# A change to a kernel

A Trainium2 kernel in raw Bass. Each change is traced through the code before it is run; then its result is given, and at the end why.

## The kernel

This version passes the check below. Parts that the changes do not touch are left out, as marked.

~~~python
from contextlib import ExitStack
from itertools import count, islice
import concourse.bass as bass
from concourse import mybir
import numpy as np
F32 = mybir.dt.float32
BF16 = mybir.dt.bfloat16
F16 = mybir.dt.float16
I32 = mybir.dt.int32
U8 = mybir.dt.uint8
ACT = mybir.ActivationFunctionType
ALU = mybir.AluOpType
AX_X = mybir.AxisListType.X
T = 64
C = 128
H = 16
DH = C // H
G = 4
HG = H // G
KEYS = 6272
CTX = 96
KT_TILES = KEYS // 128
CHUNK = 512
CHUNKS = -(-KEYS // CHUNK)
SUPER = 896
SUPERS = KEYS // SUPER
TPS = SUPER // 128
HALF = SUPER // 2
E = 8
# ... lines 30 to 35 left out
LN_EPS = 1e-5
SCALE = DH ** -0.5
# ... lines 38 to 43 stand in the diff
EARLY1 = [4, 2, 4, 2, 0]
EARLY3 = [2, 1, 1, 0, 4, 0, 2, 2, 2]
MAX_SUPERS = [3, 2, 2]
BIAS_ROW = 4096.0
QUERY_GAIN = 2.0 ** 9
# ... lines 49 to 90 left out
SMALL = ["consts", "l0x", "l0a", "l0f", "l1x", "l1a", "l1f", "l2x", "l2a", "l2f", "l3x", "l3a", "l3f"]
def width(pack):
    return sum(cols for _, _, cols in PACKS[pack])
def column(pack, name):
    at = 0
    for n, rows, cols in PACKS[pack]:
# ... lines 97 to 102 left out
        self.sem, self.base, self.order, self.sent = sem, 0, [], 0
    def stage(self, *names):
        assert self.sent == len(self.order), self.order[self.sent:]
        self.base += len(self.order)
        self.order, self.sent = list(names), 0
    def mark(self, name):
        assert self.order[self.sent] == name, (self.order[self.sent], name)
        self.sent += 1
        return self.sem, 1
    def at(self, name):
        return self.sem, self.base + self.order.index(name) + 1
class Chain:
    def __init__(self, engine, sem):
        self.engine, self.sem, self.n = engine, sem, 0
    def __call__(self, ins):
        self.n += 1
        ins.then_inc(self.sem, 1)
        self.engine.wait_ge(self.sem, self.n)
def spread(ap, axis, shape):
    return ap.unsqueeze(axis).to_broadcast(shape)
class Memory:
    def __init__(self, nc, ctx, dram):
        self.nc, self.ctx, self.dram = nc, ctx, dram
        def sb(name, shape, dt=F32):
            return ctx.enter_context(nc.sbuf_tensor(name, shape, dt))
        self.sem = lambda name: ctx.enter_context(nc.semaphore(name))
        self.homes = {}
        self.psum = ctx.enter_context(nc.psum_tensor("psum", [128, 8, 512], F32))
        self.x = sb("x", [T, C])
        self.wide = sb("wide", [128, 2 * KEYS])
        self.ctx_t = sb("ctx_t", [CTX + 2, KEYS])
        self.ring = sb("ring", [128, KT_TILES * CTX])
        self.values = sb("values", [128, KT_TILES * TILE_VALUES + 32 - PAIR])
        self.value_pairs = self.values[:, 0:KT_TILES * TILE_VALUES].rearrange("p (n r) -> p n r", r=PAIR)
        self.experts = sb("experts", [128, width("experts3")])
        self.ctx_top = sb("ctx_top", [CTX + 1, SUPERS + 1])
        self.rows = sb("rows", [T, width("rows")])
        self.packs = {}
# ... lines 141 to 150 left out
        self.ones = sb("ones", [128, 128])
        self.kernel_reversed = sb("kernel_reversed", [C, T])
        self.xn = sb("xn", [T, C])
        self.stats = sb("stats", [T, 6])
# ... lines 155 to 161 stand in the diff
        self.pool_done = Events(self.sem("pool_done"))
        self.ones_row = self.sem("ones_row")
# ... lines 164 to 169 left out
    def w(self, pack, name):
        at, rows, cols = column(pack, name)
        return self.packs[pack][0:rows, at:at + cols]
    def row(self, name):
        at, _, cols = column("rows", name)
        return self.rows[:, at:at + cols]
# ... lines 176 to 179 left out
def dve_moments(mem, source, event, slot=0):
    nc, step = mem.nc, mem.dve_step
# ... lines 182 to 188 left out
def dve_normalised(mem, out, source, when):
    mem.nc.vector.wait_ge(*mem.pool_done.at(when))
    return mem.nc.vector.tensor_scalar(out, source, mem.moments[:, 0:1], mem.rstd[:, 1:2],
                                       ALU.subtract, ALU.mult)
def load_context(mem, sp):
# ... lines 194 to 201 stand in the diff
    pool.memset(mem.value_pairs[:, :, 2 * DH:PAIR], 1.0).then_inc(event, 1)
class EarlyValues:
    def __init__(self, mem, pack):
        self.mem, self.pack = mem, pack
        self.projected, self.copied = mem.sem(f"{pack}_early_projected"), mem.sem(f"{pack}_early_copied")
        self.units_projected = self.units_copied = 0
    def tiles(self, unit):
        first = unit // 2 * TPS + unit % 2 * 4
        tiles = range(first, first + (3 if unit % 2 else 4))
        return tiles, self.mem.psum[:, 5 + unit % 2, 0:len(tiles) * C]
    def pe(self, pe, count):
        for unit in range(self.units_projected, self.units_projected + count):
# ... lines 214 to 220 stand in the diff
                last = self.mem.nc.tensor.matmul(
                    bank[:, i * C:(i + 1) * C], self.mem.ctx_t[0:CTX + 1, t * 128:(t + 1) * 128],
# ... lines 223 to 225 left out
    def act(self, act, count):
        for unit in range(self.units_copied, self.units_copied + count):
            tiles, bank = self.tiles(unit)
            act.wait_ge(self.projected, unit + 1)
            self.mem.nc.scalar.activation(
                self.mem.value_pairs[:, tiles[0] * PAIRS:(tiles[-1] + 1) * PAIRS, 0:2 * DH],
                bank.rearrange("p (n r) -> p n r", r=2 * DH), ACT.Identity).then_inc(self.copied, 1)
        self.units_copied += count
def load_pack(mem, sp, pack):
    sp.dma_start(mem.packs[pack][:, :], mem.dram[pack]).then_inc(mem.loaded[pack], 16)
def load_later(mem, sp):
    for pack in ["l0a", "l0f"]:
        load_pack(mem, sp, pack)
    sp.dma_start(mem.experts[:, 0:width("experts0")], mem.dram["experts0"]).then_inc(mem.loaded["experts0"], 16)
    for pack in ["l1x", "l1a", "l1f", "l3f"]:
        load_pack(mem, sp, pack)
def stage_load(mem):
    nc, dram = mem.nc, mem.dram
    constants_set = mem.sem("constants_set")
    with nc.Block(no_gpsimd_drain=True) as block:
# ... lines 246 to 252 stand in the diff
                .then_inc(mem.loaded["rows_first"], 16)
            load_context(mem, sp)
        @block.vector
# ... lines 256 to 262 stand in the diff
    step = mem.dve_step
    pack = "l0x"
    ps = mem.psum
    ident = mem.w("consts", "ident")
    four_heads = mem.w("consts", "four_heads")
    NUMERATOR_BANK, DEN_BANK, Y_BANK, O_BANK = 1, 2, 0, 3
    RING, PROBS = 2, 4
    HALVES = 2 * SUPERS
# ... lines 271 to 291 stand in the diff
    parts_of_keys = mem.experts[:, 0:KEYS].bitcast(F16).rearrange("p (u n k) -> p u n k", u=SUPERS, n=2)
    probs = mem.ring[:, 0:PROBS * H * T].rearrange("p (b n) -> p b n", b=PROBS)
# ... lines 294 to 296 left out
    with ExitStack() as local:
        def sb(name, shape, dt=F32):
            return local.enter_context(nc.sbuf_tensor(f"{pack}_{name}", shape, dt))
        keys_abs = sb("keys_abs", [CTX + 1, C])
        key_gain, exp_gain = sb("key_gain", [C, 1]), sb("exp_gain", [C, 1])
        bound, power, inverse = sb("bound", [C, 1]), sb("power", [C, 1]), sb("inverse", [C, 1])
        zeros16 = sb("zeros16", [1, 4 * T], BF16)
        xnT = sb("xnT", [C, T])
        QT = sb("QT", [C, T])
        Qbd = sb("Qbd", [C, HG, T])
        Q_high, Q_low = sb("Q_high", [C, HG * T], F16), sb("Q_low", [C, HG * T], F16)
        Q_stack = sb("Q_stack", [C, G, HG * T], F16)
        OT = sb("OT", [C, 2, T])
        weighed, rden = sb("weighed", [C, 2, 2, T]), sb("rden", [C, 2, T])
        residual = sb("residual", [T, C])
# ... lines 312 to 317 stand in the diff
            @block.sync
            def _(sp):
                sp.dma_start(mem.packs["consts"][:, CONSTS_FIRST:], mem.dram["consts"][:, CONSTS_FIRST:])\
                    .then_inc(mem.loaded["consts"], 16)
# ... lines 322 to 336 stand in the diff
            def _(pe):
                def keys(n):
                    if n >= 2:
                        pe.wait_ge(low_ready, n - 1)
                        pe.wait_ge(squares_ready, n - 1)
                    nc.tensor.matmul(ps[:, 1 + n % 2, 0:HALF], mem.w(pack, "Wk"),
                                     mem.ctx_t[0:CTX + 1, n * HALF:(n + 1) * HALF], start=True, stop=True)\
                        .then_inc(keys_projected, 1)
                def values(u):
                    if u >= 2:
                        pe.wait_ge(values_copied, u - 1)
                    for j in range(TPS):
                        key = u * SUPER + j * 128
                        last = nc.tensor.matmul(ps[:, 4 + 2 * (u % 2) + j // 4, (j % 4) * C:(j % 4 + 1) * C],
                                                mem.ctx_t[0:CTX + 1, key:key + 128], mem.w(pack, "Wv"),
                                                start=True, stop=True)
                    last.then_inc(values_projected, 1)
# ... lines 354 to 402 stand in the diff
                        last = nc.tensor.matmul(ps[:, 4 + pair + g // 2, (g % 2) * 256:(g % 2 + 1) * 256],
                                                stack[0:STACK, u, g, j * 128:(j + 1) * 128],
                                                Q_stack[0:STACK, g, :], start=True, stop=True)
                    last.then_inc(scores_ready, 1)
                def weigh(t):
                    pe.wait_ge(probs_ready, t + 1)
                    for pair in range(PAIRS):
                        quarter, half, at = pair % 4, pair // 4, t * TILE_VALUES + pair * PAIR
                        last = nc.tensor.matmul(
                            ps[32 * quarter:32 * quarter + 32, O_BANK, 128 * half:128 * half + 128],
                            mem.values[:, at:at + 32], probs[:, t % PROBS, 2 * T * pair:2 * T * (pair + 1)],
                            start=False, stop=t == KT_TILES - 1 and half == 1)
                    last.then_inc(pv_done, 1)
# ... lines 416 to 425 stand in the diff
                for t in range(0, KT_TILES, 2):
                    pair = range(t, min(t + 2, KT_TILES))
# ... lines 428 to 434 stand in the diff
                pe.wait_ge(*dve_done.at("weighed"))
                for a in range(2):
                    nc.tensor.matmul(ps[:, DEN_BANK, 0:2 * T], own_sum[:, a, :], weighed[:, a, :, :],
                                     start=a == 0, stop=a == 1)
                for a in range(2):
# ... lines 440 to 445 stand in the diff
                                            stop=b == 1)
                last.then_inc(*pe_done.mark("projected"))
            @block.scalar
            def _(act):
                def square(n):
                    u, half = n // 2, slice((n % 2) * HALF, (n % 2 + 1) * HALF)
# ... lines 452 to 456 left out
                def high(n):
                    u, half = n // 2, slice((n % 2) * HALF, (n % 2 + 1) * HALF)
                    nc.scalar.activation(parts_of_keys[:, u, 0, half], ps[:, 1 + n % 2, 0:HALF], ACT.Identity,
                                         scale=key_gain[:, :]).then_inc(high_ready, 1)
                def copy_values(u):
                    bank = 4 + 2 * (u % 2)
                    act.wait_ge(values_projected, u + 1)
                    nc.scalar.activation(mem.value_pairs[:, u * TPS * PAIRS:(u + 1) * TPS * PAIRS, 0:2 * DH],
# ... lines 465 to 483 stand in the diff
                        act.wait_ge(scales_ready, u + 1)
# ... lines 485 to 490 left out
                    if j in (3, 5) and u + AHEAD < SUPERS:
# ... lines 492 to 507 stand in the diff
            @block.vector
            def _(dve):
                v = nc.vector
                def high(n):
                    u, half = n // 2, slice((n % 2) * HALF, (n % 2 + 1) * HALF)
                    dve.wait_ge(squares_ready, n + 1)
                    v.tensor_scalar(parts_of_keys[:, u, 0, half], ps[:, 1 + n % 2, 0:HALF], key_gain[:, :], None,
                                    ALU.mult).then_inc(high_ready, 1)
                def low(n):
                    u, half = n // 2, slice((n % 2) * HALF, (n % 2 + 1) * HALF)
                    dve.wait_ge(high_ready, n + 1)
# ... lines 519 to 528 stand in the diff
                                    ALU.mult).then_inc(scales_ready, 1)
                def context_top(piece):
                    dve.wait_ge(mem.loaded[f"ctx{piece}"], 16)
                    for u in range(*CTX_PIECES[piece]):
                        ins = v.tensor_reduce(mem.ctx_top[:, u:u + 1], mem.ctx_t[0:CTX + 1, u * SUPER:(u + 1) * SUPER],
                                              AX_X, ALU.max, apply_absolute_value=True)
                    return ins
                dve.wait_ge(mem.loaded["x"], 16)
                dve_moments(mem, mem.x[:, :], "var")
                v.memset(zeros16[:, :], 0.0)
                dve.wait_ge(mem.loaded[pack], 16)
# ... lines 540 to 607 stand in the diff
                    .then_inc(*dve_done.mark("weighed"))
# ... lines 609 to 621 left out
def stage_long_attention(mem, level):
    nc = mem.nc
    pe_done, act_done, dve_done, pool_done = mem.pe_done, mem.act_done, mem.dve_done, mem.pool_done
    step = mem.dve_step
    pack = f"l{level}x"
    ps = mem.psum
    ident = mem.w("consts", "ident")
    four_heads = mem.w("consts", "four_heads")
# ... lines 630 to 632 left out
    HALVES = 2 * SUPERS
    STACK = 98
    BATCHES = [(0, 2), (2, 4), (4, 6), (6, 7)]
    PER_BATCH = 13
    N_CHUNKS = len(MAX_SUPERS)
# ... lines 638 to 640 left out
    first = [(n, s) for n in range(2 * MAX_SUPERS[0]) for s in range(2)]
# ... lines 642 to 659 left out
    def sem(name):
        return mem.sem(f"{pack}_{name}")
    keys_projected, high_ready, low_ready = sem("keys_projected"), sem("high_ready"), sem("low_ready")
    stacked = [sem(f"stacked{b}") for b in range(len(BATCHES))]
# ... lines 664 to 671 left out
    def stacked_with(u):
        return stacked[next(b for b, (lo, hi) in enumerate(BATCHES) if lo <= u < hi)], 16 * PER_BATCH
# ... lines 674 to 677 left out
    stack = mem.wide[:, :].bitcast(F16).rearrange("p (u g k) -> p u g k", u=SUPERS, g=G)
    parts_of_keys = mem.experts[:, 0:KEYS].bitcast(F16).rearrange("p (u n k) -> p u n k", u=SUPERS, n=2)
# ... lines 680 to 686 left out
    with ExitStack() as local:
        def sb(name, shape, dt=F32):
            return local.enter_context(nc.sbuf_tensor(f"{pack}_{name}", shape, dt))
        key_gain, query_gain = sb("key_gain", [C, 1]), sb("query_gain", [C, 1])
        exp_gain, gain = sb("exp_gain", [C, 1]), sb("gain", [C, 1])
        power, inverse = sb("power", [C, 1]), sb("inverse", [C, 1])
        q_top, q_top1 = sb("q_top", [C, 1]), sb("q_top1", [1, 1])
        spare = mem.experts[:, KEYS:KEYS + 12 * T]
        keys_abs = spare[0:CTX + 1, 10 * T:12 * T]
        xnT, QT = spare[:, 0:T], spare[:, T:2 * T]
        Qbd = spare[:, 2 * T:6 * T].rearrange("p (h t) -> p h t", t=T)
        Q_high, Q_low = spare[:, 6 * T:8 * T].bitcast(F16), spare[:, 8 * T:10 * T].bitcast(F16)
        Q_stack = sb("Q_stack", [STACK, N_CHUNKS, G, HG * T], F16)
# ... lines 700 to 709 left out
        weighed, rden = sb("weighed", [C, 2, 2, T]), sb("rden", [C, 2, T])
        residual = sb("residual", [T, C])
        with nc.Block(no_gpsimd_drain=True) as block:
            @block.sync
            def _(sp):
                for b, (lo, hi) in enumerate(BATCHES):
                    sp.wait_ge(high_ready, 2 * hi)
                    sp.wait_ge(low_ready, 2 * hi)
                    for g in range(G):
                        for block_row, part in enumerate([0, 1, 0]):
                            sp.dma_start(stack[32 * block_row:32 * block_row + 32, lo:hi, g, :],
                                         parts_of_keys[32 * g:32 * g + 32, lo:hi, part, :]).then_inc(stacked[b], 16)
# ... lines 722 to 769 left out
                nc.tensor.transpose(ps[0:C, 0, 0:T], mem.xn[:, :], ident[0:T, 0:T]).then_inc(*pe_done.mark("xnT"))
                project_more(1)
                pe.wait_ge(*dve_done.at("xnT"))
                nc.tensor.matmul(ps[0:C, 0, 256:320], mem.w(pack, "Wq"), xnT[:, :], start=True, stop=True)\
# ... lines 774 to 909 left out
            def _(pool):
                pool_rstd(mem, "var", "rstd")
# ... lines 912 to 953 left out
                v.tensor_copy(xnT[:, :], ps[0:C, 0, 0:T]).then_inc(*dve_done.mark("xnT"))
# ... lines 955 to 1076 left out
                    v.tensor_copy(gathered, last_sums).then_inc(*dve_done.mark("weighed"))
# ... lines 1078 to 1085 left out
def stage_rwkv(mem):
    nc = mem.nc
    pe_done, act_done, dve_done, pool_done = mem.pe_done, mem.act_done, mem.dve_done, mem.pool_done
    step = mem.dve_step
    ps = mem.psum
    ident = mem.w("consts", "ident")
# ... lines 1092 to 1096 left out
    def w(name):
        return mem.w("l0a", name)
    with ExitStack() as local:
        def sb(name, shape, dt=F32):
            return local.enter_context(nc.sbuf_tensor("l0a_" + name, shape, dt))
# ... lines 1102 to 1170 left out
            def _(pool):
                pool_rstd(mem, "var", "rstd")
                pool_rstd(mem, "a_var", "a_rstd")
                pool_rstd(mem, "c_var", "c_rstd")
# ... lines 1175 to 1251 left out
        self.mem, self.name, self.n, self.chunks, self.function = mem, name, experts, hidden // C, function
# ... lines 1253 to 1265 left out
        lo, hi = b * self.per_bank, min(self.n, (b + 1) * self.per_bank)
# ... lines 1267 to 1279 left out
        mem, nc = self.mem, self.mem.nc
# ... lines 1281 to 1286 left out
        mem, nc, w = self.mem, self.mem.nc, self.chunks
# ... lines 1288 to 1311 left out
        mem, v = self.mem, self.mem.nc.vector
# ... lines 1313 to 1326 left out
        mem, v, ch = self.mem, self.mem.nc.vector, self.chunks
# ... lines 1328 to 1339 left out
        mem = self.mem
# ... lines 1341 to 1343 left out
    v, step = mem.nc.vector, mem.dve_step
# ... lines 1345 to 1352 left out
    v, step = mem.nc.vector, mem.dve_step
# ... lines 1354 to 1357 left out
def stage_topk_experts(mem, level):
    nc = mem.nc
    pe_done, act_done, dve_done, pool_done = mem.pe_done, mem.act_done, mem.dve_done, mem.pool_done
    step = mem.dve_step
    name = f"l{level}f"
    n_experts = E + (level == 3)
    ps = mem.psum
# ... lines 1365 to 1371 left out
    with ExitStack() as local:
        def sb(label, shape, dt=F32):
            return local.enter_context(nc.sbuf_tensor(f"{name}_{label}", shape, dt))
        experts = Experts(mem, sb, name, n_experts, HID, ACT.Gelu_apprx_tanh, (w1, w2))
        xnT = sb("xnT", [C, T])
        scores, top, total = sb("scores", [T, E]), sb("top", [T, 1]), sb("total", [T, 1])
        padded, work, best, mask = sb("padded", [T, 16]), sb("work", [T, 16]), sb("best", [T, 8]), sb("mask", [T, E])
# ... lines 1379 to 1393 left out
            def _(act):
                act.wait_ge(*dve_done.at("scores"))
                nc.scalar.activation(padded[:, 0:E], scores[:, :], ACT.Exp).then_inc(*act_done.mark("exp"))
                experts.act_hidden(act)
            @block.gpsimd
            def _(pool):
                pool_rstd(mem, "var", "rstd")
# ... lines 1401 to 1407 left out
                v.tensor_copy(xnT[:, :], ps[0:C, 0, 0:T]).then_inc(*dve_done.mark("xnT"))
# ... lines 1409 to 1431 left out
    DVE = ["Qbd", "less_max", "probs", "PT", "OT"]
    def __init__(self, mem, sb, mask):
        self.mem, self.mask = mem, mask
        self.QT, self.KT, self.V = sb("QT", [C, T]), sb("KT", [C, T]), sb("V", [T, C])
        at = iter(range(self.RING, mem.ring.shape[1], HG * T))
# ... lines 1437 to 1439 left out
        self.Qbd, self.weighted, self.S, self.P = ring(1), ring(1), ring(2), ring(2)
# ... lines 1441 to 1444 left out
        nc, mem, ps = self.mem.nc, self.mem, self.mem.psum
# ... lines 1446 to 1467 left out
        mem = self.mem
# ... lines 1469 to 1471 left out
        mem, shape = self.mem, [C, HG, T]
# ... lines 1473 to 1476 left out
        mem, v, step, ps = self.mem, self.mem.nc.vector, self.mem.dve_step, self.mem.psum
# ... lines 1478 to 1503 left out
    pe_done, act_done, dve_done, pool_done = mem.pe_done, mem.act_done, mem.dve_done, mem.pool_done
    step, ps = mem.dve_step, mem.psum
    ident = mem.w("consts", "ident")
# ... lines 1507 to 1515 left out
        xnT = sb("xnT", [C, T])
        qkv = sb("qkv", [T, (QK + G) * DH])
        squares, unit = sb("squares", [T, QK, DH]), sb("unit", [T, QK, DH])
        sums, norms, half = sb("sums", [T, QK]), sb("norms", [T, QK]), sb("half", [T, QK])
# ... lines 1520 to 1523 left out
            def _(sp):
                sp.wait_ge(mem.mask_row, 1)
                sp.dma_start(mem.ctx_t[CTX + 1:CTX + 2, :].rearrange("o (n k) -> o n k", n=KT_TILES), mem.mask_bias[:, :])\
                    .then_inc(mem.loaded["mask"], 16)
# ... lines 1528 to 1530 left out
                nc.tensor.transpose(ps[0:C, 0, 0:T], mem.xn[:, :], ident[0:T, 0:T]).then_inc(*pe_done.mark("xnT"))
# ... lines 1532 to 1544 left out
            def _(act):
                heads.act(act)
            @block.gpsimd
            def _(pool):
                pool_rstd(mem, "var", "rstd")
                pool_power(mem, norms[:, :], sums[:, :], half[:, :], dve_done.at("squares"), "norms")
# ... lines 1551 to 1560 left out
                v.tensor_copy(xnT[:, :], ps[0:C, 0, 0:T]).then_inc(*dve_done.mark("xnT"))
# ... lines 1562 to 1565 left out
                v.tensor_reduce(sums[:, :], squares[:, :, :], AX_X, ALU.add).then_inc(*dve_done.mark("squares"))
# ... lines 1567 to 1591 left out
    pe_done, act_done, dve_done, pool_done = mem.pe_done, mem.act_done, mem.dve_done, mem.pool_done
    step, ps = mem.dve_step, mem.psum
    ident = mem.w("consts", "ident")
# ... lines 1595 to 1655 left out
            def _(act):
                act.wait_ge(mem.loaded["l1f"], 16)
                at, _, _ = column("l1f", "clip_x")
                nc.scalar.activation(clips[:, :], mem.packs["l1f"][:, at:at + 2], ACT.Exp, scale=-1.0)\
                    .then_inc(*act_done.mark("clips"))
                act.wait_ge(*pe_done.at("gate_up"))
                nc.scalar.activation(silu[:, :], ps[0:T, 5, 0:FFQ], ACT.Silu).then_inc(*act_done.mark("silu"))
            @block.gpsimd
            def _(pool):
                pool_rstd(mem, "var", "rstd")
# ... lines 1666 to 1729 left out
    pe_done, act_done, dve_done, pool_done = mem.pe_done, mem.act_done, mem.dve_done, mem.pool_done
    step, ps = mem.dve_step, mem.psum
# ... lines 1732 to 1737 left out
    def w(name):
        return mem.w("l2a", name)
# ... lines 1740 to 1747 left out
            def _(sp):
                sp.dma_start(mem.experts[:, 0:width("experts2")], mem.dram["experts2"])\
                    .then_inc(mem.loaded["experts2"], 16)
# ... lines 1751 to 1766 left out
            def _(act):
                heads.act(act)
                early.act(act, sum(EARLY3[0:4]))
            @block.gpsimd
            def _(pool):
                pool_rstd(mem, "var", "rstd")
                pool_value_ones(mem, mem.value_ones)
                pool.wait_ge(mem.value_ones, 2)
# ... lines 1775 to 1806 left out
    def w(name):
        return mem.w("l2f", name)
# ... lines 1809 to 1852 left out
            def _(act):
                heads.act(act)
                early.act(act, sum(EARLY3[4:8]))
                act.wait_ge(*dve_done.at("scores"))
                nc.scalar.activation(exps[:, :], scores[:, :], ACT.Exp).then_inc(*act_done.mark("gate_exps"))
                early.act(act, EARLY3[8])
                experts.act_hidden(act)
            @block.gpsimd
            def _(pool):
                pool_rstd(mem, "var", "rstd")
                pool_rstd(mem, "mid_var", "mid_rstd")
                pool_rstd(mem, "out_var", "out_rstd")
# ... lines 1865 to 1967 left out
            def _(act):
                act.wait_ge(*dve_done.at("less_max"))
                nc.scalar.activation(P[:, :], S[:, :], ACT.Exp, accum_out=total[:, :])\
                    .then_inc(*act_done.mark("exps"))
                act.wait_ge(*dve_done.at("out"))
                nc.scalar.activation(out[:, :], out[:, :], ACT.Tanh).then_inc(*act_done.mark("tanh"))
            @block.gpsimd
            def _(pool):
                pool_rstd(mem, "var", "rstd")
# ... lines 1977 to 2033 left out
        def w(name):
            return mem.w("l2x", name)
# ... lines 2036 to 2154 left out
    def w(name):
        return mem.w("l2x", name)
# ... lines 2157 to 2187 left out
            def _(sp):
                for name in ["l2a", "l2f", "l3a"]:
                    load_pack(mem, sp, name)
                sp.dma_start(token8[:, :], mem.dram["token_mask"].to_broadcast([C, T])).then_inc(masks_loaded, 16)
                sp.dma_start(ctx_tiles, mem.dram["ctx_tiles"]).then_inc(tiles_loaded, 16)
                sp.wait_ge(tiles_loaded, 16)
# ... lines 2194 to 2293 left out
            def _(pool):
                pool_rstd(mem, "var", "rstd")
                pool_rstd(mem, "a_var", "a_rstd")
                state_kernel.pool(pool)
                pool_rstd(mem, "x_mid_var", "h_rstd")
                pool_rstd(mem, "out_var", "out_rstd")
# ... lines 2300 to 2411 left out
        def _(sp):
            sp.dma_start(mem.dram["out"], mem.x[:, :]).then_inc(stored, 16)
            sp.wait_ge(stored, 16)
            for pack in SMALL:
                sp.wait_ge(mem.loaded[pack], 16)
# ... lines 2417 to 2568 left out
~~~

## The check

Each version is built for the chip and then run in the instruction-level simulator with its race detector on. The run must end, and the outputs must be finite and agree with the reference within bounds. A version can fail by a data race, a semaphore race, a deadlock, NaN or inf, wrong values, a read of memory that it has not written, or a refusal by the build. The simulator fills memory that was never written with NaN and refuses most reads of bytes that still belong to an earlier tile.

## Change 1, to the kernel above

~~~diff
--- before.py
+++ after.py
@@ -38,6 +38,7 @@
 LOWEST = -3.0e38
 CTX_PIECES = [(0, 2), (2, 4), (4, 6), (6, 7)]
 CONSTS_FIRST = 128 + HG
+WARMING = 5
 PAIRS = H // 2
 PAIR = 2 * DH + 1
 TILE_VALUES = PAIRS * PAIR
@@ -155,7 +156,7 @@
         self.moments = sb("moments", [T, 2])
         self.rstd = sb("rstd", [T, 2])
         self.loaded = {p: self.sem("loaded_" + p) for p in
-                       SMALL + ["x", "consts_first", "rows_first", "ctx0", "ctx1", "ctx2", "ctx3", "mask", "rows", "experts0", "experts2", "experts3"]}
+                       SMALL + ["x", "consts_first", "rows_first", "l0x_rest", "ctx0", "ctx1", "ctx2", "ctx3", "mask", "rows", "experts0", "experts2", "experts3"]}
         self.pe_done = Events(self.sem("pe_done"))
         self.act_done = Events(self.sem("act_done"))
         self.dve_done = Events(self.sem("dve_done"))
@@ -194,8 +195,12 @@
     for n, (lo, hi) in enumerate(CTX_PIECES):
         piece = slice(lo * SUPER, hi * SUPER)
         sp.dma_start(mem.ctx_t[0:CTX, piece], mem.dram["ctx_t"][:, piece]).then_inc(mem.loaded[f"ctx{n}"], 16)
-def pool_ones_row(mem):
-    mem.nc.gpsimd.memset(mem.ctx_t[CTX:CTX + 1, :], 1.0).then_inc(mem.ones_row, 1)
+def ones_row(mem, engine, half):
+    engine.memset(mem.ctx_t[CTX:CTX + 1, half * KEYS // 2:(half + 1) * KEYS // 2], 1.0).then_inc(mem.ones_row, 1)
+def warm(mem, pe, count):
+    for _ in range(count):
+        mem.nc.tensor.matmul(mem.psum[:, 2, 0:512], mem.ones[:, :], spread(mem.ones[:, :], 1, [128, 4, 128]),
+                             start=True, stop=True)
 def pool_value_ones(mem, event):
     pool = mem.nc.gpsimd
     mem.pool_step(pool.memset(mem.values[:, KT_TILES * TILE_VALUES:], 0.0))
@@ -214,7 +219,7 @@
             tiles, bank = self.tiles(unit)
             if unit == 0:
                 pe.wait_ge(self.mem.loaded[self.pack], 16)
-                pe.wait_ge(self.mem.ones_row, 1)
+                pe.wait_ge(self.mem.ones_row, 2)
             if unit >= 2:
                 pe.wait_ge(self.copied, unit - 1)
             for i, t in enumerate(tiles):
@@ -246,7 +251,7 @@
         @block.sync
         def _(sp):
             sp.dma_start(mem.x[:, :], dram["x"]).then_inc(mem.loaded["x"], 16)
-            load_pack(mem, sp, "l0x")
+            sp.dma_start(mem.packs["l0x"][:, 0:3 * C], dram["l0x"][:, 0:3 * C]).then_inc(mem.loaded["l0x"], 16)
             sp.dma_start(mem.packs["consts"][:, 0:CONSTS_FIRST], dram["consts"][:, 0:CONSTS_FIRST])\
                 .then_inc(mem.loaded["consts_first"], 16)
             sp.dma_start(mem.rows[:, 0:C], dram["rows"][:, 0:C].to_broadcast([T, C]))\
@@ -256,7 +261,15 @@
         def _(dve):
             nc.vector.memset(mem.ones[:, :], 1.0).then_inc(constants_set, 1)
             nc.vector.memset(mem.minus_half[:, :], -0.5).then_inc(constants_set, 1)
+            ones_row(mem, nc.vector, 0)
             dve.wait_ge(constants_set, 2)
+        @block.gpsimd
+        def _(pool):
+            ones_row(mem, nc.gpsimd, 1)
+        @block.tensor
+        def _(pe):
+            pe.wait_ge(constants_set, 1)
+            warm(mem, pe, WARMING)
 def stage_first_attention(mem):
     nc = mem.nc
     pe_done, act_done, dve_done, pool_done = mem.pe_done, mem.act_done, mem.dve_done, mem.pool_done
@@ -271,21 +284,27 @@
     STACK = 96
     PARTS = 12
     AHEAD = 3
-    act_done.stage()
+    BATCHES = [(0, 1), (1, 3), (3, 5), (5, 7)]
+    blocks = [(g, block_row) for g in range(G) for block_row in range(3)]
+    OF_SCALAR = [(g, 2) for g in range(G)]
+    OF_SYNC = [[block for block in blocks if b or block not in OF_SCALAR] for b in range(len(BATCHES))]
+    act_done.stage("Q_stack")
     pe_done.stage("xnT", "Qp", "QT", "key_bound", "own", "projected")
-    dve_done.stage("var", "xn", "xnT", "q_sum", "Qn", "QT", "bounds", "key_gain", "Q_stack", "weighed",
+    dve_done.stage("var", "xn", "xnT", "q_sum", "Qn", "QT", "Q_parts", "bounds", "key_gain", "weighed",
                    "OT", "out_var", "x")
     pool_done.stage("rstd", "q_rsqrt", "out_rstd")
     def sem(name):
         return mem.sem(f"{pack}_{name}")
     keys_projected, high_ready, low_ready = sem("keys_projected"), sem("high_ready"), sem("low_ready")
-    stacked = [sem(f"stacked{u}") for u in range(SUPERS)]
+    stacked = [sem(f"stacked{b}") for b in range(len(BATCHES))]
+    rows_ready, turned = sem("rows_ready"), sem("turned")
+    def stacked_with(u):
+        return stacked[next(b for b, (lo, hi) in enumerate(BATCHES) if lo <= u < hi)], 16 * PARTS
     values_projected, values_copied = sem("values_projected"), sem("values_copied")
     scores_ready, probs_ready = sem("scores_ready"), sem("probs_ready")
     pv_done = sem("pv_done")
     squares_ready, norms_ready = sem("squares_ready"), sem("norms_ready")
-    key_sums_ready, key_rsqrt_ready, scales_ready = (
-        sem("key_sums_ready"), sem("key_rsqrt_ready"), sem("scales_ready"))
+    key_rsqrt_ready, scales_ready = sem("key_rsqrt_ready"), sem("scales_ready")
     def tiles_of(u):
         return slice(u * TPS, (u + 1) * TPS)
     stack = mem.wide[:, :].bitcast(F16).rearrange("p (u g k) -> p u g k", u=SUPERS, g=G)
@@ -312,6 +331,7 @@
         Qp, Qn, sq = sb("Qp", [T, C]), sb("Qn", [T, C]), sb("sq", [T, C])
         q_sum, q_rsqrt = sb("q_sum", [T, 1]), sb("q_rsqrt", [T, 1])
         squares = mem.experts[:, KEYS:KEYS + 2 * SUPER].rearrange("p (n k) -> p n k", n=2)
+        norm_rows = mem.experts[0:64, KEYS + 2 * SUPER:KEYS + 2 * SUPER + 512]            .rearrange("q (p t) -> q p t", t=4)
         key_sums, key_scale = sb("key_sums", [128, KT_TILES]), sb("key_scale", [128, KT_TILES])
         z, zn = sb("z", [T, C]), sb("zn", [T, C])
         with nc.Block(no_gpsimd_drain=True) as block:
@@ -322,15 +342,34 @@
                 sp.dma_start(mem.rows[:, C:], mem.dram["rows"][:, C:].to_broadcast([T, width("rows") - C]))\
                     .then_inc(mem.loaded["rows"], 16)
                 sp.dma_start(mem.mask8[:, :], mem.dram["context_mask"]).then_inc(mem.loaded["mask"], 16)
-                for u in range(SUPERS):
-                    sp.wait_ge(high_ready, 2 * u + 2)
-                    sp.wait_ge(low_ready, 2 * u + 2)
-                    for g in range(G):
-                        for block_row, part in enumerate([0, 1, 0]):
-                            sp.dma_start(stack[32 * block_row:32 * block_row + 32, u, g, :],
-                                         parts_of_keys[32 * g:32 * g + 32, u, part, :]).then_inc(stacked[u], 16)
+                sp.dma_start(mem.packs["l0x"][:, 3 * C:], mem.dram["l0x"][:, 3 * C:])\
+                    .then_inc(mem.loaded["l0x_rest"], 16)
+                def turn_norms(u):
+                    sp.wait_ge(rows_ready, u + 1)
+                    for quarter, first, tiles in [(0, 0, 4), (1, 4, 3)]:
+                        sp.dma_start(key_sums[:, u * TPS + first:u * TPS + first + tiles],
+                                     norm_rows[32 * quarter:32 * quarter + 1, :, 0:tiles]).then_inc(turned, 16)
+                def stack_keys(b):
+                    lo, hi = BATCHES[b]
+                    sp.wait_ge(high_ready, 2 * hi)
+                    sp.wait_ge(low_ready, 2 * hi)
+                    for g, block_row in OF_SYNC[b]:
+                        sp.dma_start(stack[32 * block_row:32 * block_row + 32, lo:hi, g, :],
+                                     parts_of_keys[32 * g:32 * g + 32, lo:hi, block_row % 2, :]).then_inc(stacked[b], 16)
+                turn_norms(0)
+                stack_keys(0)
+                turn_norms(1)
+                stack_keys(1)
+                turn_norms(2)
+                turn_norms(3)
+                stack_keys(2)
+                turn_norms(4)
+                turn_norms(5)
+                stack_keys(3)
+                turn_norms(6)
                 for semaphore in stacked:
                     sp.wait_ge(semaphore, 16 * PARTS)
+                sp.wait_ge(turned, 32 * SUPERS)
                 sp.wait_ge(norms_ready, SUPERS)
                 load_later(mem, sp)
             @block.tensor
@@ -354,49 +393,51 @@
                 def norms(u):
                     pe.wait_ge(squares_ready, 2 * u + 2)
                     if u:
-                        pe.wait_ge(key_sums_ready, u)
-                    for j in range(TPS):
-                        t = u * TPS + j
-                        last = nc.tensor.matmul(ps[:, 0, 384 + t:385 + t], squares[:, u % 2, j * 128:(j + 1) * 128],
-                                                mem.ones[:, 0:1], start=True, stop=True)
+                        pe.wait_ge(rows_ready, u)
+                    for quarter, first, tiles in [(0, 0, 4), (1, 4, 3)]:
+                        last = nc.tensor.matmul(ps[32 * quarter:32 * quarter + 32, 0, 0:128 * tiles], mem.ones[:, 0:32],
+                                                squares[:, u % 2, 128 * first:128 * (first + tiles)],
+                                                start=True, stop=True)
                     last.then_inc(norms_ready, 1)
+                warm(mem, pe, 2)
+                pe.wait_ge(mem.loaded["consts_first"], 16)
+                pe.wait_ge(*dve_done.at("xn"))
+                nc.tensor.transpose(ps[0:C, 3, 0:T], mem.xn[:, :], ident[0:T, 0:T]).then_inc(*pe_done.mark("xnT"))
                 pe.wait_ge(mem.loaded[pack], 16)
-                pe.wait_ge(mem.ones_row, 1)
+                pe.wait_ge(mem.ones_row, 2)
                 pe.wait_ge(mem.loaded["ctx0"], 16)
                 values(0)
-                pe.wait_ge(mem.loaded["consts_first"], 16)
-                pe.wait_ge(*dve_done.at("xn"))
-                nc.tensor.transpose(ps[0:C, 0, 0:T], mem.xn[:, :], ident[0:T, 0:T]).then_inc(*pe_done.mark("xnT"))
+                pe.wait_ge(*dve_done.at("xnT"))
+                nc.tensor.matmul(ps[0:T, 3, 192:320], xnT[:, :], mem.w(pack, "Wq"), start=True, stop=True)\
+                    .then_inc(*pe_done.mark("Qp"))
                 values(1)
-                pe.wait_ge(*dve_done.at("xnT"))
-                nc.tensor.matmul(ps[0:T, 0, 192:320], xnT[:, :], mem.w(pack, "Wq"), start=True, stop=True)\
-                    .then_inc(*pe_done.mark("Qp"))
                 pe.wait_ge(mem.loaded["ctx1"], 16)
                 values(2)
                 pe.wait_ge(*dve_done.at("Qn"))
-                nc.tensor.transpose(ps[0:C, 0, 320:384], Qn[:, :], ident[0:T, 0:T]).then_inc(*pe_done.mark("QT"))
-                values(3)
+                nc.tensor.transpose(ps[0:C, 3, 320:384], Qn[:, :], ident[0:T, 0:T]).then_inc(*pe_done.mark("QT"))
                 keys(0)
                 keys(1)
+                values(3)
+                norms(0)
                 pe.wait_ge(mem.loaded["ctx2"], 16)
                 values(4)
+                values(5)
                 pe.wait_ge(*dve_done.at("bounds"))
-                nc.tensor.matmul(ps[:, 0, 64:192], mem.ones[0:CTX + 1, :], keys_abs[:, :], start=True, stop=True)\
+                nc.tensor.matmul(ps[:, 3, 64:192], mem.ones[0:CTX + 1, :], keys_abs[:, :], start=True, stop=True)\
                     .then_inc(*pe_done.mark("key_bound"))
-                values(5)
                 pe.wait_ge(mem.loaded["ctx3"], 16)
                 values(6)
                 keys(2)
-                pe.wait_ge(*dve_done.at("key_gain"))
-                norms(0)
-                for n in range(3, 2 * AHEAD):
+                keys(3)
+                norms(1)
+                for n in range(4, 2 * AHEAD):
                     keys(n)
-                pe.wait_ge(*dve_done.at("Q_stack"))
+                pe.wait_ge(*act_done.at("Q_stack"))
                 pe.wait_ge(values_copied, SUPERS)
                 pe.wait_ge(mem.value_ones, 1)
                 def scores(t):
                     u, j, pair = t // TPS, t % TPS, 2 * (t % RING)
-                    pe.wait_ge(stacked[u], 16 * PARTS)
+                    pe.wait_ge(*stacked_with(u))
                     if t >= RING:
                         pe.wait_ge(probs_ready, t - RING + 1)
                     for g in range(G):
@@ -416,10 +457,11 @@
                 def prepare(t):
                     for tile in (t, t + 1):
                         u, j = tile // TPS, tile % TPS
-                        if j == 0 and u + 1 < SUPERS:
-                            norms(u + 1)
+                        if j == 0 and u + 2 < SUPERS:
+                            norms(u + 2)
                         if j in (2, 4) and u + AHEAD < SUPERS:
                             keys(2 * (u + AHEAD) + j // 4)
+                pe.wait_ge(*dve_done.at("key_gain"))
                 nc.tensor.matmul(ps[:, O_BANK, 0:4 * T], zeros16[:, 0:128], zeros16[:, :], start=True, stop=False)
                 scores(0)
                 scores(1)
@@ -428,7 +470,8 @@
                     for tile in pair:
                         if tile + 2 < KT_TILES:
                             scores(tile + 2)
-                    prepare(t)
+                        if tile == t:
+                            prepare(t)
                     for tile in pair:
                         weigh(tile)
                 pe.wait_ge(mem.loaded["consts"], 16)
@@ -440,6 +483,7 @@
                     last = nc.tensor.matmul(ps[:, NUMERATOR_BANK, 0:2 * T], own_head[:, a, :], weighed[:, a, :, :],
                                             start=a == 0, stop=a == 1)
                 last.then_inc(*pe_done.mark("own"))
+                pe.wait_ge(mem.loaded["l0x_rest"], 16)
                 pe.wait_ge(*dve_done.at("OT"))
                 for b in range(2):
                     last = nc.tensor.matmul(ps[0:T, Y_BANK, 0:C], OT[:, b, :], wo_halves[:, b, :], start=b == 0,
@@ -465,19 +509,29 @@
                                          ps[:, bank:bank + 2, :].rearrange("p b n -> p (b n)")[:, 0:SUPER]
                                          .rearrange("p (n r) -> p n r", r=2 * DH), ACT.Identity)\
                         .then_inc(values_copied, 1)
-                for u in range(4):
+                for u in range(3):
                     copy_values(u)
                 square(0)
                 square(1)
+                copy_values(3)
+                act.wait_ge(*dve_done.at("Q_parts"))
+                for g in range(G):
+                    for block_row, part in enumerate([Q_high, Q_high, Q_low]):
+                        ins = nc.scalar.activation(Q_stack[32 * block_row:32 * block_row + 32, g, :],
+                                                   part[32 * g:32 * g + 32, :], ACT.Identity)
+                ins.then_inc(*act_done.mark("Q_stack"))
                 copy_values(4)
                 act.wait_ge(*dve_done.at("key_gain"))
                 high(0)
                 high(1)
                 copy_values(5)
+                act.wait_ge(low_ready, 2)
+                for g, block_row in OF_SCALAR:
+                    act.dma_start(stack[32 * block_row:32 * block_row + 32, 0:1, g, :],
+                                  parts_of_keys[32 * g:32 * g + 32, 0:1, 0, :]).then_inc(stacked[0], 16)
                 copy_values(6)
                 for n in range(2, 2 * AHEAD):
                     square(n)
-                    high(n)
                 for t in range(KT_TILES):
                     u, j, pair = t // TPS, t % TPS, 2 * (t % RING)
                     if j == 0:
@@ -492,16 +546,15 @@
                         square(2 * (u + AHEAD) + j // 4)
             @block.gpsimd
             def _(pool):
-                pool_ones_row(mem)
+                pool.wait_ge(mem.ones_row, 2)
                 pool_rstd(mem, "var", "rstd")
-                pool.wait_ge(mem.ones_row, 1)
                 pool.wait_ge(*pool_done.at("rstd"))
                 pool_value_ones(mem, mem.value_ones)
                 pool.wait_ge(mem.value_ones, 1)
                 pool_power(mem, q_rsqrt[:, :], q_sum[:, :], mem.minus_half[0:T, 0:1],
                            dve_done.at("q_sum"), "q_rsqrt")
                 for u in range(SUPERS):
-                    pool.wait_ge(key_sums_ready, u + 1)
+                    pool.wait_ge(turned, 32 * (u + 1))
                     nc.gpsimd.tensor_tensor(key_scale[:, tiles_of(u)], key_sums[:, tiles_of(u)],
                                             mem.minus_half[:, tiles_of(u)], ALU.pow).then_inc(key_rsqrt_ready, 1)
                 pool_rstd(mem, "out_var", "out_rstd")
@@ -519,10 +572,14 @@
                     v.scalar_tensor_tensor(out=parts_of_keys[:, u, 1, half], in0=ps[:, 1 + n % 2, 0:HALF],
                                            scalar=key_gain[:, :], in1=parts_of_keys[:, u, 0, half],
                                            op0=ALU.mult, op1=ALU.subtract).then_inc(low_ready, 1)
-                def take_key_sums(u):
+                def take_norms(u):
                     dve.wait_ge(norms_ready, u + 1)
-                    v.tensor_scalar(key_sums[:, tiles_of(u)], ps[:, 0, 384:384 + KT_TILES][:, tiles_of(u)],
-                                    1e-24, None, ALU.max).then_inc(key_sums_ready, 1)
+                    if u:
+                        dve.wait_ge(turned, 32 * u)
+                    v.tensor_scalar(norm_rows[0:64, :, 0:3].rearrange("q p t -> q t p"),
+                                    ps[0:64, 0, 0:384].rearrange("q (t p) -> q t p", t=3), 1e-24, None, ALU.max)
+                    v.tensor_scalar(norm_rows[0:32, :, 3], ps[0:32, 0, 384:512], 1e-24, None, ALU.max)\
+                        .then_inc(rows_ready, 1)
                 def scale_keys(u):
                     dve.wait_ge(key_rsqrt_ready, u + 1)
                     v.tensor_scalar(key_scale[:, tiles_of(u)], key_scale[:, tiles_of(u)], exp_gain[:, :], None,
@@ -540,68 +597,65 @@
                 step(v.tensor_scalar(keys_abs[:, :].bitcast(I32), mem.w(pack, "Wk").bitcast(I32), MAGNITUDE_BITS,
                                      None, ALU.bitwise_and))
                 dve_normalised(mem, mem.xn[:, :], mem.x[:, :], "rstd").then_inc(*dve_done.mark("xn"))
-                dve.wait_ge(mem.ones_row, 1)
+                dve.wait_ge(mem.ones_row, 2)
+                dve.wait_ge(*pe_done.at("xnT"))
+                v.tensor_copy(xnT[:, :], ps[0:C, 3, 0:T]).then_inc(*dve_done.mark("xnT"))
                 context_top(0)
-                dve.wait_ge(*pe_done.at("xnT"))
-                v.tensor_copy(xnT[:, :], ps[0:C, 0, 0:T]).then_inc(*dve_done.mark("xnT"))
                 dve.wait_ge(mem.loaded["rows_first"], 16)
                 dve.wait_ge(*pe_done.at("Qp"))
-                step(v.tensor_tensor(Qp[:, :], ps[0:T, 0, 192:320], mem.row("l0x_bq"), ALU.add))
+                step(v.tensor_tensor(Qp[:, :], ps[0:T, 3, 192:320], mem.row("l0x_bq"), ALU.add))
                 step(v.tensor_tensor(sq[:, :], Qp[:, :], Qp[:, :], ALU.mult))
                 step(v.tensor_reduce(q_sum[:, :], sq[:, :], AX_X, ALU.add))
                 v.tensor_scalar(q_sum[:, :], q_sum[:, :], 1e-24, None, ALU.max)\
                     .then_inc(*dve_done.mark("q_sum"))
-                context_top(1)
                 dve.wait_ge(*pool_done.at("q_rsqrt"))
                 v.tensor_scalar(Qn[:, :], Qp[:, :], q_rsqrt[:, :], None, ALU.mult)\
                     .then_inc(*dve_done.mark("Qn"))
+                context_top(1)
+                dve.wait_ge(*pe_done.at("QT"))
+                v.tensor_scalar(QT[:, :], ps[0:C, 3, 320:384], SCALE * QUERY_GAIN, None, ALU.mult)\
+                    .then_inc(*dve_done.mark("QT"))
+                dve.wait_ge(mem.loaded["consts_first"], 16)
+                dve.wait_ge(*dve_done.at("QT"))
+                step(v.tensor_tensor(Qbd[:, :, :], spread(QT[:, :], 1, [C, HG, T]),
+                                     spread(four_heads, 2, [C, HG, T]), ALU.mult))
+                whole = Qbd[:, :, :].rearrange("p h t -> p (h t)")
+                step(v.tensor_copy(Q_high[:, :], whole))
+                v.tensor_tensor(Q_low[:, :], whole, Q_high[:, :], ALU.subtract).then_inc(*dve_done.mark("Q_parts"))
                 context_top(2)
-                dve.wait_ge(*pe_done.at("QT"))
-                v.tensor_scalar(QT[:, :], ps[0:C, 0, 320:384], SCALE * QUERY_GAIN, None, ALU.mult)\
-                    .then_inc(*dve_done.mark("QT"))
                 step(context_top(3))
                 step(v.tensor_reduce(mem.ctx_top[:, SUPERS:SUPERS + 1], mem.ctx_top[:, 0:SUPERS], AX_X, ALU.max))
                 v.tensor_scalar(keys_abs[:, :], keys_abs[:, :], mem.ctx_top[:, SUPERS:SUPERS + 1], None, ALU.mult)\
                     .then_inc(*dve_done.mark("bounds"))
-                dve.wait_ge(mem.loaded["consts_first"], 16)
-                dve.wait_ge(*dve_done.at("QT"))
-                step(v.tensor_tensor(Qbd[:, :, :], spread(QT[:, :], 1, [C, HG, T]),
-                                     spread(four_heads, 2, [C, HG, T]), ALU.mult))
+                take_norms(0)
                 dve.wait_ge(*pe_done.at("key_bound"))
-                step(v.tensor_reduce(bound[:, :], ps[:, 0, 64:192], AX_X, ALU.max))
+                step(v.tensor_reduce(bound[:, :], ps[:, 3, 64:192], AX_X, ALU.max))
                 step(v.tensor_scalar(power[:, :], bound[:, :], 1e-30, None, ALU.max))
                 bits = power[:, :].bitcast(I32)
                 step(v.tensor_scalar(bits, bits, EXPONENT_BITS, None, ALU.bitwise_and))
                 step(v.reciprocal(inverse[:, :], power[:, :]))
                 v.tensor_scalar(key_gain[:, :], inverse[:, :], 2.0 ** 13, None, ALU.mult)\
                     .then_inc(*dve_done.mark("key_gain"))
-                whole = Qbd[:, :, :].rearrange("p h t -> p (h t)")
-                step(v.tensor_copy(Q_high[:, :], whole))
                 dve.wait_ge(*dve_done.at("key_gain"))
                 low(0)
                 low(1)
-                step(v.tensor_tensor(Q_low[:, :], whole, Q_high[:, :], ALU.subtract))
-                v.tensor_scalar(exp_gain[:, :], power[:, :], 2.0 ** -13 / QUERY_GAIN, None, ALU.mult)
-                for g in range(G):
-                    for block_row, part in enumerate([Q_high, Q_high, Q_low]):
-                        ins = v.tensor_copy(Q_stack[32 * block_row:32 * block_row + 32, g, :],
-                                            part[32 * g:32 * g + 32, :])
-                ins.then_inc(*dve_done.mark("Q_stack"))
-                dve.wait_ge(*dve_done.at("Q_stack"))
-                low(2)
-                take_key_sums(0)
-                low(3)
-                scale_keys(0)
-                for n in range(4, 2 * AHEAD):
+                step(v.tensor_scalar(exp_gain[:, :], power[:, :], 2.0 ** -13 / QUERY_GAIN, None, ALU.mult))
+                for n in range(2, 2 * AHEAD):
+                    high(n)
                     low(n)
+                    if n == 2:
+                        scale_keys(0)
+                    if n == 3:
+                        take_norms(1)
+                scale_keys(1)
                 dve.wait_ge(mem.loaded["rows"], 16)
                 step(v.tensor_tensor(residual[:, :], Qp[:, :], mem.row("l0x_bo"), ALU.add))
-                for u in range(1, SUPERS):
-                    take_key_sums(u)
-                    scale_keys(u)
-                    for n in range(2 * (u + AHEAD - 1), min(2 * (u + AHEAD), HALVES)):
+                for u in range(2, SUPERS):
+                    take_norms(u)
+                    for n in range(2 * (u + AHEAD - 2), min(2 * (u + AHEAD - 1), HALVES)):
                         high(n)
                         low(n)
+                    scale_keys(u)
                 dve.wait_ge(pv_done, KT_TILES)
                 v.tensor_copy(weighed[:, :, :, :].rearrange("p a b q -> p b a q"),
                               ps[:, O_BANK, 0:4 * T].rearrange("p (b a q) -> p b a q", b=2, a=2))\
~~~

### Trace

**1. Hunks in order.**
- `WARMING = 5`; new semaphore `l0x_rest`.
- `pool_ones_row` becomes `ones_row(mem, engine, half)`; `warm` writes PSUM bank 2.
- `EarlyValues` waits `ones_row` 2.
- The first `l0x` DMA covers columns 0:384.
- `stage_load`: DVE and Pool memset half a row each, and PE warms.
- Event orders, `BATCHES`, `OF_SYNC`, `rows_ready`, `turned`, `stacked_with`; `norm_rows` in `mem.experts` at KEYS+1792..KEYS+2304.
- SP: `turn_norms`, `stack_keys`, `l0x_rest`.
- PE: norms become rows in bank 0; xnT, Qp, QT and key_bound move to bank 3; new waits.
- ACT: builds `Q_stack`, issues four DMAs, drops `high(2..5)`.
- Pool waits `turned`; DVE gets `take_norms` and a new order.

**2. Ones row.** The halves are 0:3136 and 3136:6272 of partition 96, and the context DMAs write 0:96. Two engines increment, so could a wait pass on one half? Printed readers all wait for 2: PE before `values(0)`, DVE before `context_top(0)`, Pool, and EarlyValues.

**3. Warm-up.** The stationary operand is `mem.ones[:, :]`; the moving operand is 4x128 with a zero step; the output is 512 fp32, one bank. PE waits `constants_set` 1. Both increments come from DVE, a strict FIFO, and the ones memset is first. Bank 2 is next written by `keys(1)`, also on PE, with `start=True`.

**4. l0x split.** Wk, Wq and Wv need columns 0:384. The PACKS layout is left out; `3 * C` fits three C-wide matrices. Each semaphore gets one DMA. The output projection waits `loaded["l0x_rest"]`. The definitions of `own_sum` and `wo_halves` are left out.

**5. Event order.** DVE marks var, xn, xnT, q_sum, Qn, QT, Q_parts, bounds, key_gain, weighed, exactly as staged. PE marks xnT, Qp, QT, key_bound, as staged. ACT marks `Q_stack` once.

**6. Bank 3.** Is a PE write possible during a DVE read? Qp waits `dve_done.at("xnT")`. QT waits Qn, which follows the Qp read. key_bound waits bounds, which follows the QT read on DVE. The zero matmul to O_BANK=3 waits key_gain, which follows `step(v.tensor_reduce(bound...))`. Values use banks 4..7 and keys use 1 and 2. All separated.

**7. Norm rows layout.** Quarter 0 writes partitions 0..31, columns 0:512 (tiles 0..3). Quarter 1 writes 32..63, columns 0:384 (tiles 4..6). DVE reads 0:64 by 0:384, then 0:32 by 384:512, so every byte read was written. `norm_rows[q,p,t]` sits at 4p+t. `turn_norms` moves [1,128,4] to `key_sums` columns 7u..7u+3, and [1,128,3] to 7u+4..7u+6. Ranks differ between source and destination, but the counts are 512 and 384 on both sides; a DMA may change partitions this way, as dim 0 is the only partition step on each side. The `experts3` width is left out.

**8. Norm ordering.** PE `norms(u)` waits `rows_ready` u, so bank 0 is not rewritten during the DVE read. Only the second DVE instruction increments; DVE's FIFO covers the first. DVE waits `turned` 32u before rewriting `norm_rows`. Could two DMAs sharing `turned` pass a wait early? Every wait is for the full sum of the two, and pair u+1 needs `rows_ready` u+2, which needs `turned` 32(u+1). Closed. `load_later` is preceded by `turned` 224, `norms_ready` 7 and all `stacked`.

**9. Stacking counts.** Batch 0 has 8 SP blocks plus 4 ACT blocks, 12x16=192. The others have 12 each on SP. `block_row % 2` gives parts 0,1,0. ACT waits `low_ready` 2, which implies both highs. `stacked_with` yields batch indices 0,1,1,2,2,3,3 and 192.

**10. Start-up cycle?** PE: values(0), Qp, values(1), values(2), QT, keys(0), keys(1), values(3), norms(0). ACT: copies 0..2, squares 0,1, copy 3. `norms(0)` gets `squares_ready` 2. values(5) needs `values_copied` 4, met before ACT waits Q_parts. DVE reaches Q_parts from QT alone. DVE's `take_norms(0)` sits before the key_bound wait, while PE issues norms(0) before its bounds wait. values(6) needs copy 4, which ACT does after Q_stack. keys(2) needs `low_ready` 1: key_gain, ACT `high(0)`, DVE `low(0)`. keys(3) gives square(3), norms(1) gets 4 squares, and keys(4) needs low(2). No cycle appears.

**11. Moved highs.** DVE `high(2)` waits `squares_ready` 3, so ACT's bank read is over; `keys(n+2)` waits low(n). `high_ready` changes producer only after DVE's `low(1)` saw 2, so no increments mix. After `take_norms(1)`, `scale_keys(1)` needs `turned` 64, issued by SP before `stack_keys(1)`.

**12. Main loop.** Tile 0: norms(2) needs squares 6 and rows 2, both done in advance. Tiles 2 and 4: keys(6), keys(7); ACT squares them at 3 and 5. DVE u=2 handles n=6,7, then `scale_keys(2)`, needed by tile 14. Tile 7: norms(3) needs squares 8; PE is past `probs_ready` 7. For u=3, n=8,9 need squares at tiles 10 and 12; `stack_keys(2)` needs 10 lows, and scores(21) is issued around t=18. SP's preceding `turn_norms(3)` depends on norms(3), tile 7. Last: u=5 handles 12,13, squared at 24 and 26, before scores(35); norms(6) is at tile 28; u=6 has an empty range. Square(6) reuses buffer 1 after norms(1); `square`'s waits are left out.

**13. Q_stack on ACT.** It makes fp16 SBUF copies in 32-partition blocks at 0, 32 and 64. `Q_high` is closed by `step`, and `Q_low` carries `Q_parts`, which ACT waits. PE waits `act_done.at("Q_stack")`. `exp_gain` is now under `step` before `scale_keys`.

**14. Weighing.** No fault is found. The riskiest new access is the reuse of `norm_rows` between DVE and the turning DMAs; `dve.wait_ge(turned, 32 * u)` closes it. What remains is unseen: the l0x column layout, the experts width and `square`'s waits. The forecast is a pass.

Verdict before the run: it passes the check (chance of passing: 83 in 100).

### Result

The version passed the check. It also gave the right result on a Trainium2 chip.

## Why change 1 passed

A near version failed with a semaphore race:

~~~text
SemaphoreRace: DVE (I-79) waits for semaphore $130 ones_row >= 1, which can be met by Pool (I-69) (incremented it to 1) and also by DVE (I-64) (incremented it to 2): on hardware the wait may pass after either.
~~~

From that version to this one:

~~~diff
--- before.py
+++ after.py
@@ -264,5 +264,4 @@
             ones_row(mem, nc.vector, 0)
             dve.wait_ge(constants_set, 2)
-            dve.wait_ge(mem.ones_row, 1)
         @block.gpsimd
         def _(pool):
~~~

The easiest place to break is `ones_row`. Before this change, one Pool memset wrote the whole row and made the only increment, so `wait_ge(mem.ones_row, 1)` had one meaning. Now `ones_row(mem, nc.vector, 0)` and `ones_row(mem, nc.gpsimd, 1)` each write 3136 columns and each add 1, with nothing ordering the two engines. Only the sum 2 proves both halves are written. Every printed wait asks for it: PE before `values(0)`, DVE before `context_top(0)`, Pool before `pool_rstd`, and `EarlyValues.pe`.

The near version differs by one line, `dve.wait_ge(mem.ones_row, 1)` in `stage_load`. The message names that wait and both increments, Pool (I-69) and DVE (I-64). Here that line is absent.

The rule comes from the message: a threshold that either of two unordered increments can meet is a semaphore race. In the near version no printed line needed that wait, because the row's DVE readers come after the later wait for 2. Wrong data on a chip is therefore unlikely (not run).

`pe.wait_ge(constants_set, 1)` is a different case. Both increments come from DVE, whose queue the Trainium skill calls strict FIFO, so 1 always means the memset of `mem.ones`.

The trace in hindsight. The forecast was right. Step 2 decided it: it named two incrementing engines and found every printed wait at 2; a wait at 1 is the fault of the near version. Step 3 is false where it says "Bank 2 is next written by `keys(1)`": `warm(mem, pe, 2)` in the first attention stage writes bank 2 twice before that, also on PE. Its conclusion stands. Steps 4 and 7 left the column layout of `l0x` and the width of `mem.experts` open, and step 12 leaned on the left-out waits of `square`. The pass settles these for the build and the simulator, and the chip run gave the right result. The recounts of steps 8, 9 and 12 agree with the code.

To carry over. When one initialising write is split between two engines that increment the same semaphore, check that every wait on it, including one that guards nothing, asks for the full sum. A smaller threshold is sound where each increment it does not count is ordered after the wait or after the increments it counts, as when compute instructions of a single in-order engine make them all.
